# A change to a kernel

A Trainium2 kernel in raw Bass. Each change is traced through the code before it is run; then its result is given, and at the end why.

## The inputs

From the reference program:

~~~python
kernel_name = 'mk_seq_postln_d1_jaxref_r8_d99791'
_drawn_inputs = setup_inputs
def setup_inputs(seed: int=0):
    np.random.seed(seed)
    _w = jnp.asarray
    def _L0_attn_setup():
        import jax, jax.numpy as jnp
        import numpy as np
        D_MODEL = 128
        N_HEADS = 16
        HEAD_DIM = D_MODEL // N_HEADS
        SCALE = HEAD_DIM ** (-0.5)
        MIN_VAL = jnp.finfo(jnp.float32).min
        def _split_heads(y):
            B, T, _ = y.shape
            return y.reshape(B, T, N_HEADS, HEAD_DIM).transpose(0, 2, 1, 3)
        key = jax.random.key(seed)
        ks = jax.random.split(key, 7)
        B, T = (1, 256)
        s = D_MODEL ** (-0.5)
        return {'x': jax.random.normal(ks[0], (B, T, D_MODEL), dtype=jnp.float32), 'Wq': jax.random.normal(ks[1], (D_MODEL, D_MODEL), dtype=jnp.float32) * s, 'Wk1': jax.random.normal(ks[2], (D_MODEL, D_MODEL), dtype=jnp.float32) * s, 'Wk2': jax.random.normal(ks[3], (D_MODEL, D_MODEL), dtype=jnp.float32) * s, 'Wv': jax.random.normal(ks[4], (D_MODEL, D_MODEL), dtype=jnp.float32) * s, 'Wo': jax.random.normal(ks[5], (D_MODEL, D_MODEL), dtype=jnp.float32) * s, 'lambda_logit': jnp.zeros((N_HEADS,), dtype=jnp.float32)}
    _L0_attn_in = _L0_attn_setup()
    def _L0_ffn_setup():
        import jax, jax.numpy as jnp
        import numpy as np
        E = 8
        K = 2
        D = 128
        H = 4 * D
        EPS = 1e-05
        TEMP = 1.5
        key = jax.random.key(seed)
        ks = jax.random.split(key, 6)
        B, T = (2, 256)
        x = jax.random.normal(ks[0], (B, T, D), dtype=jnp.float32)
        gamma = jnp.ones((D,), dtype=jnp.float32)
        beta = jnp.zeros((D,), dtype=jnp.float32)
        router_w = jax.random.normal(ks[1], (E, D), dtype=jnp.float32) * 0.02
        W1 = jax.random.normal(ks[2], (E, D, H), dtype=jnp.float32) * 0.02
        W2 = jax.random.normal(ks[3], (E, H, D), dtype=jnp.float32) * 0.02
        return {'x': x, 'gamma': gamma, 'beta': beta, 'router_w': router_w, 'W1': W1, 'W2': W2}
    _L0_ffn_in = _L0_ffn_setup()
    _d = {'L0_attn_x': _L0_attn_in['x'], 'L0_attn_Wq': _L0_attn_in['Wq'], 'L0_attn_Wk1': _L0_attn_in['Wk1'], 'L0_attn_Wk2': _L0_attn_in['Wk2'], 'L0_attn_Wv': _L0_attn_in['Wv'], 'L0_attn_Wo': _L0_attn_in['Wo'], 'L0_attn_lambda_logit': _L0_attn_in['lambda_logit'], 'L0_ffn_gamma': _L0_ffn_in['gamma'], 'L0_ffn_beta': _L0_ffn_in['beta'], 'L0_ffn_router_w': _L0_ffn_in['router_w'], 'L0_ffn_W1': _L0_ffn_in['W1'], 'L0_ffn_W2': _L0_ffn_in['W2']}
    _x0 = _d['L0_attn_x']
    _d['L0_attn_x'] = jax.random.normal(jax.random.fold_in(jax.random.key(seed), 1), (8, 512, 128), dtype=_x0.dtype)
    del _x0
    return _d
def setup_inputs(seed=0):
    import zlib
    import numpy as np
    out = dict(_drawn_inputs(seed))
    spreads = {'L0_attn_lambda_logit': (0.0, 0.8), 'L0_ffn_gamma': (1.0, 0.6), 'L0_ffn_beta': (0.0, 0.8)}
    factors = {'L0_ffn_router_w': 8.0, 'L0_ffn_W1': 8.0, 'L0_ffn_W2': 8.0}
    for name, (base, spread) in spreads.items():
        noise = np.random.default_rng([zlib.crc32(name.encode()), seed]).standard_normal(out[name].shape)
        drawn = base * np.exp(spread * noise) if base else spread * noise
        out[name] = jnp.asarray(drawn.astype(out[name].dtype))
    for name, factor in factors.items():
        out[name] = (out[name] * factor).astype(out[name].dtype)
    return out
~~~

## The kernel

This version passes the check below. Parts that the changes do not touch are left out, as marked.

~~~python
import concourse.bass as bass
from concourse import mybir
from contextlib import ExitStack
FP32, BF16 = mybir.dt.float32, mybir.dt.bfloat16
INT32, UINT32 = mybir.dt.int32, mybir.dt.uint32
ALU, ACT, AX = mybir.AluOpType, mybir.ActivationFunctionType, mybir.AxisListType
B, T, D = 8, 512, 128
NH, HD = 16, 8
P = 128
NT = T // P
E, F = 8, 512
NF = F // P
TOP = 2
TILES = (TOP * T + E * (P - 1)) // P
CHUNKS = [range(c, min(c + NT, TILES)) for c in range(0, TILES, NT)]
QUAD = 4
NG = NH // QUAD
UNITS = NH * NT
WIDE = 512
STRIP = P // QUAD
SCALE = float(HD) ** -0.5
EPS, TEMP, DENOM_MIN = 1e-5, 1.5, 1e-6
MASKED = -1e30
CREDIT = 32
LAG_EXP = 1
LAG_DIFF = 4
LAG_TRANS = 6
LAG_COPY = LAG_TRANS + 1
LAG_ABS = 6
LAG_DEN = LAG_ABS + 1
LAG_PV = LAG_COPY + 1
LAG_SIDE = 1
EXP_RING, DIFF_RING = 8, 12
PAIR_CHUNKS = (((3, 0, 0),), ((2, 0, 0), (0, 0, 384)), ((1, 0, 0), (1, 1, 256)), ((3, 1, 0),), ((2, 1, 0), (0, 1, 384)))
PLACE_OF_TILE = {3: 0, 2: 1, 0: 2, 1: 3}
PAIRS = NH // 2
KINDS = len(PAIR_CHUNKS)
SLOTS = PAIRS * KINDS
GROUP = SLOTS // NG
SUM_SETS = {1: (0, 3, 1), 2: (3, 8, 4), 4: (4, 7, 1)}
SUM_SET_OF = (0, 0, 1, 2, 2)
PV_ORDER = (1, 3, 2, 0)
V_SLOT = 8
PV_STEPS = ((7, 0, ((1, 0), (1, 1))), (8, 0, ((3, 0), (3, 1))), (9, 0, ((3, 2), (3, 3), (2, 0))),
            (9, 1, ((2, 1), (2, 2))), (9, 2, ((0, 0),)))
SIDE, SIDE_LAST = {}, {}
LAST_SLOTS = {"den_T": 9, "divide": 9, "out_proj": 10, "norms": 12, "xn_T": 15, "logits": 16, "router_exp": 17, "count": 22, "place": 23, "scatter": 23, ("weights", 0): 24, ("weights", 1): 37, "sorted": 28}
POST_SLOTS = {"spread": 7, "den_T": 10, "divide": 10, "out_proj": 12, "norms": 17, "xn_T": 21, "logits": 23, "router_exp": 24, "count": 29, "place": 31, "sorted": 43, "norm3": 96, "finish": 98}
HIDDEN_SLOTS = (45, 46, 49, 51, 53, 55, 59, 60, 64, 66, 68, 70, 73, 75, 77)
EXPERT_SLOTS = (48, 50, 52, 54, 56, 58, 62, 63, 67, 69, 71, 73, 76, 77, 79)
WEIGHT_SLOTS = (41, 43, 45, 47, 49, 51, 55, 56, 61, 62, 62, 66, 69, 70, 70)
TURN_SLOTS = (44, 51, 58, 65)
Y_OUT_SLOTS = (57, 67, 76, 83)
SCATTER_SLOTS = (31, 32, 32, 34, 34, 35, 36, 37)
GATHER_SLOTS = (82, 83, 85, 85, 87, 88, 88, 90)
COMBINE_SLOTS = (86, 86, 88, 90, 91, 91, 91, 93)
STACK_SLOT = 33
WEIGHTS_AHEAD = 4
LATE_RING = EXP_RING + DIFF_RING // 2
LATE_AGAIN = WEIGHTS_AHEAD + LATE_RING
LATE = 2 * TILES - WEIGHTS_AHEAD
LATE_FIRST = 7
CLEAR_SLOT = 4
PARTS_SLOT = 7
PREP_SLOTS = (15, 18, 22, 23, 24)
def units_of(c):
    pair, kind = divmod(c, KINDS)
    first = pair * 2 * NT
    for t, second, col in PAIR_CHUNKS[kind]:
        yield t, pair, second, col, first + NT * second + PLACE_OF_TILE[t]
def head_of(pair, second):
    return NG * (2 * (pair % 2) + second) + pair // 2
def reductions(c):
    kind = c % KINDS
    units = list(units_of(c))
    if kind == 2:
        return [(0, 2, 256, units[0][4], NT)]
    return [(i, 1, (u[0] + 1) * P, u[4], 1) for i, u in enumerate(units)]
REDUCTIONS = [0]
EXPS = [0]
DVE_CHUNKS = (0, 5, 15, 20, 30, 33, 35)
SCALED = [0]
for _c in range(SLOTS):
    REDUCTIONS.append(REDUCTIONS[-1] + len(reductions(_c)))
    EXPS.append(EXPS[-1] + 2 * len(list(units_of(_c))))
    SCALED.append(SCALED[-1] + (0 if _c in DVE_CHUNKS else len(list(units_of(_c)))))
SETS = PAIRS * len(SUM_SETS)
def exps_done(c, k):
    return EXPS[c] + (EXPS[c + 1] - EXPS[c]) * (k + 1) // 2
def maxima_done(c, k):
    return 2 * REDUCTIONS[c] + (REDUCTIONS[c + 1] - REDUCTIONS[c]) * (k + 1)
def pv_done_for(c):
    last = {0: 3, 1: 0, 2: 1, 3: 3, 4: 0}[c % KINDS]
    return c // GROUP * NT + PV_ORDER.index(last) + 1
def _place(side, last):
    def put(slot, *task):
        side.setdefault(slot, []).append(task)
    for name, slot in POST_SLOTS.items():
        put(LAST_SLOTS.get(name, slot) if last else slot, "post", name)
    for name, slots in (("weights", WEIGHT_SLOTS), ("turn", TURN_SLOTS), ("hidden", HIDDEN_SLOTS),
                        ("expert", EXPERT_SLOTS), ("y_out", Y_OUT_SLOTS), ("scatter", SCATTER_SLOTS),
                        ("gather", GATHER_SLOTS), ("combine", COMBINE_SLOTS)):
        for i, slot in enumerate(slots):
            put(LAST_SLOTS.get((name, i), LAST_SLOTS.get(name, slot)) if last else slot, "post", name, i)
    if not last:
        for n, slot in enumerate(PREP_SLOTS):
            put(slot, "prep", ("x_T", "proj", "proj", "proj", "values")[n], max(n - 1, 0))
_place(SIDE, False)
_place(SIDE_LAST, True)
LAST_BODY = B + (max(SIDE) + 3) // SLOTS
ROUTE_STEPS, ROUTE_PLACES = 16, 4
ROUTE_SLOT, ROUTE_SLOT_LAST = (next(slot for slot in side for t in side[slot] if t[1] == "router_exp") + 1
                               for side in (SIDE, SIDE_LAST))
POST_TASKS = [t for s in sorted(SIDE) for t in SIDE[s] if t[0] == "post"]
PREP_TASKS = [t for s in sorted(SIDE) for t in SIDE[s] if t[0] == "prep"]
PSUM_TASKS = ("den_T", "out_proj", "xn_T", "logits", "count", "place", "turn", "hidden", "expert",
              "x_T", "proj", "values")
EXPERT_PSUM = ("turn", "hidden", "expert")
STORED = (0, 1, 2, 0, 1)
PARTS_STORED = (3, len(STORED), len(STORED))
WINDOWS = (0, 1, 2)
STACK = 3 * len(WINDOWS) * HD
class Signal:
    def __init__(self, sem, per_batch, step=1, credit=CREDIT):
        self.sem, self.per, self.step, self.credit = sem, per_batch, step, credit
    def after(self, batch, n):
        return max((batch * self.per + n) * self.step + self.credit, 1)
def build(nc, x, wqT, wk1T, wk2T, wvT, woT, lam, gamma, beta, rwT, w12, out):
    ctx = ExitStack()
    with ctx:
        def sb(name, shape, dt=FP32):
            return ctx.enter_context(nc.sbuf_tensor(name, shape, dt))
        def pb(name, shape):
            return ctx.enter_context(nc.psum_tensor(name, shape, FP32))
        signals = []
        def signal(name, per_batch, step=1):
            signals.append(Signal(ctx.enter_context(nc.semaphore(name)), per_batch, step))
            return signals[-1]
        def pool_dma(name, per_batch):
            return Signal(ctx.enter_context(nc.semaphore(name)), per_batch, 16, 0)
        ident = sb("ident", [P, P])
        ident_bf = sb("ident_bf", [P, P], BF16)
        causal_bf = sb("causal_bf", [P, P], BF16)
        ones_row = sb("ones_row", [1, P])
        minus_half = sb("minus_half", [P, 2, NT])
        rank = sb("rank", [P, NT, E])
        lam_row = sb("lam_row", [1, NH])
        lam_all = sb("lam_all", [P, NH])
        gamma_col, beta_col = sb("gamma_col", [P, 1]), sb("beta_col", [P, 1])
        wq_sb = sb("wq_sb", [P, 3, P])
        wv_sb, wo_sb = sb("wv_sb", [P, P]), sb("wo_sb", [P, P])
        rw_sb = sb("rw_sb", [P, E])
        before = sb("before", [P, P])
        ones = sb("ones", [P, P])
# ... lines 155 to 163 left out
        scratch = nc.dram_tensor("parts_dram", [3, NH, len(STORED), HD, T], BF16).ap()
        x_sorted = [nc.dram_tensor(f"x_sorted{i}_dram", [TILES * P, D], FP32).ap() for i in range(2)]
        y_dram = [nc.dram_tensor(f"y_sorted{i}_dram", [TILES * P, D], FP32).ap() for i in range(2)]
# ... lines 167 to 217 left out
        heads = pb("heads", [P, T])
        side = [pb(f"side{n}", [P, 512]) for n in range(2)]
        CONSTS = 20 + E
        weights_in = ctx.enter_context(nc.semaphore("weights_in"))
        sorted_cleared = ctx.enter_context(nc.semaphore("sorted_cleared"))
        consts_made = ctx.enter_context(nc.semaphore("consts_made"))
        lam_spread = ctx.enter_context(nc.semaphore("lam_spread"))
        lam_exp = ctx.enter_context(nc.semaphore("lam_exp"))
        lam_done = ctx.enter_context(nc.semaphore("lam_done"))
# ... lines 227 to 253 left out
        expert_psum = signal("expert_psum", len(CHUNKS) + 2 * TILES)
        counted = signal("counted", 1)
        placed = signal("placed", 6)
        scattered = pool_dma("scattered", TOP * NT)
        sorted_in = signal("sorted_in", len(CHUNKS), 16)
        turned = signal("turned", len(CHUNKS))
        weights_loaded = [signal(f"weights_loaded{i}", 1, 16) for i in range(WEIGHTS_AHEAD)]
        late_loaded = [ctx.enter_context(nc.semaphore(f"late_loaded{i}")) for i in range(LATE)]
        y_copied = signal("y_copied", TILES)
        y_sorted_out = [signal(f"y_sorted_out{i}", len(CHUNKS) // 2, 16) for i in range(2)]
        gathered = [pool_dma(f"gathered{i}", 1) for i in range(TOP * NT)]
        combined = signal("combined", TOP * NT)
        inv_spread = signal("inv_spread", 1)
        denT_copied = signal("denT_copied", 1)
        attnT_done = signal("attnT_done", 1)
        r1_done = signal("r1_done", 1)
        moments_done = signal("moments_done", 1)
        eps_added = signal("eps_added", 2)
        rstd_done = signal("rstd_done", 1)
        last_moments = signal("last_moments", 1)
        last_eps = signal("last_eps", 1)
        last_rstd = signal("last_rstd", 1)
        acc_set = signal("acc_set", 1)
        xh_done = signal("xh_done", 1)
        xnT_copied = signal("xnT_copied", 1)
        logit_step = signal("logit_step", 2)
        router_exp = signal("router_exp", 1)
        route_step = signal("route_step", ROUTE_STEPS)
        tanh_done = signal("tanh_done", TILES)
        hidden_done = signal("hidden_done", TILES)
        y_done = signal("y_done", 1)
        y_stored = signal("y_stored", 1, 16)
        def reader(task):
            name = task[1]
            return {
                "den_T": (denT_copied, 1), "out_proj": (r1_done, 1), "xn_T": (xnT_copied, 1),
                "logits": (logit_step, 2), "x_T": (xT_copied, 1), "values": (v_evacuated, 1),
                "proj": (rest_made, task[2] + 1) if name == "proj" else None,
                "count": (counted, 1), "place": (placed, 2),
                "turn": (turned, task[2] + 1) if name == "turn" else None,
                "hidden": (hidden_done, task[2] + 1) if name == "hidden" else None,
                "expert": (y_copied, task[2] + 1) if name == "expert" else None,
            }[name]
        def side_list(b, slot):
            for late in (2, 1, 0):
                table = SIDE_LAST if b - 1 - late == B - 1 else SIDE
                for task in table.get(slot + late * SLOTS, []):
                    n = b + 1 if task[0] == "prep" else b - 1 - late
                    if 0 <= n < B:
                        yield task, n
        wide = side + [scores[:, i, k, :] for i in range(2) for k in range(2)]
        bank_of, bank_waits, last_in = {}, {}, {}
        placed_in = 0
        for b in range(-1, LAST_BODY + 1):
            banks = len(wide) if b >= B else len(side)
            for slot in range(SLOTS):
                for task, n in side_list(b, slot):
                    if task[1] not in PSUM_TASKS:
                        continue
                    number = placed_in % banks
                    placed_in += 1
                    bank_of[n, task] = number
                    if number in last_in:
                        m, used = last_in[number]
                        bank_waits[n, task] = (*reader(used)[:1], m, reader(used)[1])
                    elif number >= len(side):
                        bank_waits[n, task] = (exp_done, B - 1, EXPS[SLOTS])
                    last_in[number] = (n, task)
        psum_count = {}
        for tasks in (POST_TASKS, PREP_TASKS):
            for experts in (False, True):
                chosen = [t for t in tasks if t[1] in PSUM_TASKS and (t[1] in EXPERT_PSUM) == experts]
                for n, t in enumerate(chosen):
                    psum_count[t] = n + 1
        late_of = [exps[:, i, :, :].rearrange("p k q -> p (k q)") for i in range(EXP_RING)] + \
            [diffT[:, i:i + 2, :].rearrange("p k q -> p (k q)") for i in range(0, DIFF_RING, 2)]
        def late(n, j):
            return (n - (B - 2)) * TILES + j
        def weights_of(n, j):
            place = late(n, j) % LATE_AGAIN
            if late(n, j) < WEIGHTS_AHEAD:
                return w12_sb[:, (n * TILES + j) % WEIGHTS_AHEAD, :]
            if place < WEIGHTS_AHEAD:
                return w12_sb[:, ((B - 2) * TILES + place) % WEIGHTS_AHEAD, :]
            return late_of[place - WEIGHTS_AHEAD]
        def psum_of(task):
            if task[1] in EXPERT_PSUM:
                return expert_psum
            return post_psum if task[0] == "post" else prep_psum
        def run(engine, body):
            body(-1, ())
            for b in range(B):
                body(b, ("attention",))
            body(B, ("trail",))
            for b in range(B + 1, LAST_BODY + 1):
                body(b, ())
        def chunks(b, stages, slot, lag):
            c = slot - lag
            if c >= 0:
                return [(b, c)] if "attention" in stages else []
            if "trail" in stages or ("attention" in stages and b):
                return [(b - 1, c + SLOTS)]
            return []
        def ring_e(n, c):
            return (n * SLOTS + c) % EXP_RING
        def ring_d(n, c):
            return (n * SLOTS + c) % DIFF_RING
        def diff_ready(n, c):
            by_dve = sum(i <= c for i in DVE_CHUNKS)
            made, count = (diff_dve_done, by_dve) if c in DVE_CHUNKS else (diff_done, c + 1 - by_dve)
            return made.sem, made.after(n, count)
        def earlier(n, c, by):
            return divmod(n * SLOTS + c - by, SLOTS)
        def task_bank(n, task):
            return wide[bank_of[n, task]] if (n, task) in bank_of else None
        def side_tasks(b, slot, lag=0):
            if slot < lag:
                b, slot = b - 1, slot + SLOTS
            for task, n in side_list(b, slot - lag):
                yield task, n, task_bank(n, task)
        def tiles(ap):
            return ap.rearrange("p (t d) -> p t d", t=NT)
        block = ctx.enter_context(nc.Block())
        @block.sync
        def _(sp):
            def rows(ap, b):
                return ap[b, :, :].rearrange("(t p) d -> p t d", p=P) if isinstance(b, int) else \
                    ap[bass.ds(b, 1), :, :].rearrange("o (t p) d -> p (o t) d", p=P)
# ... lines 382 to 389 left out
            def load_weights(n, j):
                i = n * TILES + j
                if late(n, j) < WEIGHTS_AHEAD:
                    m, used = divmod(i - WEIGHTS_AHEAD, TILES)
                    sp.wait_ge(expert_psum.sem, expert_psum.after(m, psum_count[("post", "expert", used)]))
                    loaded = weights_loaded[i % WEIGHTS_AHEAD].sem
                else:
                    loaded = late_loaded[late(n, j) - WEIGHTS_AHEAD]
                    if late(n, j) >= LATE_AGAIN:
                        used = late(n, j) - LATE_AGAIN
                        sp.wait_ge(expert_psum.sem, expert_psum.after(B - 2, psum_count[("post", "expert", used)]))
                    elif late(n, j) - WEIGHTS_AHEAD < EXP_RING:
                        sp.wait_ge(trans_done.sem, trans_done.after(B - 1, SLOTS))
                        sp.wait_ge(abs_done.sem, abs_done.after(B - 1, REDUCTIONS[SLOTS]))
# ... lines 404 to 407 left out
            def sorted_part(name, n, task):
                if name == "sorted":
                    sp.wait_ge(scattered.sem, scattered.after(n, TOP * NT))
                    sp.wait_ge(turned.sem, turned.after(n - 1, len(CHUNKS)))
                    for c in CHUNKS:
                        sp.dma_start(xg[:, c[0]:c[-1] + 1, :], pools(x_sorted[n % 2][c[0] * P:(c[-1] + 1) * P, :]))\
                          .then_inc(sorted_in.sem, 16)
                if name == "weights":
                    j = task[2]
                    if j == 0:
                        sp.wait_ge(placed.sem, placed.after(n, 6))
                    if late(n, j) < WEIGHTS_AHEAD:
                        load_weights(n, j)
                    elif n == B - 2 and j == WEIGHTS_AHEAD:
                        for ahead in range(WEIGHTS_AHEAD, TILES):
                            load_weights(n, ahead)
                    elif n == B - 1 and j == 0:
                        for ahead in range(LATE_FIRST):
                            load_weights(n, ahead)
                    elif n == B - 1 and j == 1:
                        for ahead in range(LATE_FIRST, TILES):
                            load_weights(n, ahead)
                if name == "y_out":
# ... lines 431 to 434 left out
                    sp.dma_start(pools(y_dram[n % 2][c[0] * P:(c[-1] + 1) * P, :]), y_sorted[:, task[2] % 2, 0:len(c), :])\
                      .then_inc(y_sorted_out[task[2] % 2].sem, 16)
                if name == "finish":
                    sp.wait_ge(y_done.sem, y_done.after(n, 1))
                    sp.dma_start(rows(out, n), y_out[:, :, :]).then_inc(y_stored.sem, 16)
            def parts_part(n, z):
                sp.wait_ge(lo_made.sem, lo_made.after(n, z + 1))
                for g in range(NG):
                    sp.wait_ge(stack_in[g].sem, stack_in[g].after(n - 1, 3 * len(WINDOWS)))
                for slot, part in enumerate(STORED[:PARTS_STORED[z]]):
                    sp.dma_start(scratch[z, :, slot, :, :], parts[:, z, part, :]).then_inc(parts_out[z].sem, 16)
            def stack_part(n, g):
                sp.wait_ge(score_done.sem, score_done.after(n - 1, 2 * (g + 1) * GROUP))
                for z in range(3):
                    sp.wait_ge(parts_out[z].sem, parts_out[z].after(n, PARTS_STORED[z]))
                    for i, window in enumerate(WINDOWS):
                        slot = window if z else 0
                        sp.dma_start(stack[3 * HD * i:3 * HD * (i + 1), z, g * QUAD:(g + 1) * QUAD, :],
                                     scratch[z, g:NH:NG, slot:slot + 3, :, :].rearrange("h s d t -> (s d) h t"))\
                          .then_inc(stack_in[g].sem, 16)
            def body(b, stages):
                for slot in range(SLOTS):
# ... lines 457 to 466 left out
                    for task, n, _ in side_tasks(b, slot):
                        if task[0] == "post":
                            sorted_part(task[1], n, task)
                    for task, n, _ in side_tasks(b, slot, PARTS_SLOT):
# ... lines 471 to 483 left out
        def _(pool):
# ... lines 485 to 511 left out
            def body(b, stages):
                for slot in range(SLOTS):
                    for n, c in chunks(b, stages, slot, LAG_DIFF):
                        pair, kind = divmod(c, KINDS)
                        ring = ring_e(n, c)
                        count = pair * len(SUM_SETS) + SUM_SET_OF[kind] + 1
                        if kind in (0, 2, 3):
                            last = [k for k in SUM_SETS if SUM_SET_OF[k] == SUM_SET_OF[kind]][0]
# ... lines 520 to 527 left out
                        if c in DVE_CHUNKS:
                            continue
                        pool.wait_ge(lam_l1_done.sem, lam_l1_done.after(n, count))
                        pool.wait_ge(inv_l2_done.sem, inv_l2_done.after(n, count))
                        for t, _, _, col, i in units_of(c):
                            w = (t + 1) * P
# ... lines 534 to 539 left out
                    for task, n, bank in side_tasks(b, slot, 2 * LAG_SIDE):
                        name = task[1]
                        if name == "proj":
# ... lines 543 to 547 left out
                            nc.gpsimd.tensor_tensor(parts[:, z, 2, :], rest[:, :], parts[:, z, 1, :],
                                                    ALU.subtract).then_inc(lo_made.sem, 1)
                        if name == "scatter":
                            i = task[2]
                            if i == 0:
# ... lines 553 to 559 left out
                        if name == "gather":
# ... lines 561 to 565 left out
                            nc.gpsimd.indirect_dma_start(
                                y_back[:, i, :], None, y_dram[n % 2][:, :],
                                bass.IndirectOffsetOnAxis(ap=place_int[:, n % 2, i:i + 1], axis=0)).then_inc(gathered[i].sem, 16)
                        if name == "out_proj":
                            pool.wait_ge(moments_done.sem, moments_done.after(n, 1))
                            nc.gpsimd.tensor_scalar(var_eps[:, 0, :], mv[:, 0, :, 1], EPS, 0.25, ALU.add, ALU.mult)\
# ... lines 572 to 575 left out
                            nc.gpsimd.tensor_tensor(rstd[:, 0:2, :], var_eps[:, 0:2, :], minus_half[:, 0:2, :], ALU.pow)\
                                .then_inc(rstd_done.sem, 1)
                        if name == "norm3":
                            pool.wait_ge(last_moments.sem, last_moments.after(n, 1))
                            nc.gpsimd.tensor_scalar(var_eps[:, 2, :], mv[:, 1, :, 1], EPS, None, ALU.add)\
# ... lines 581 to 587 left out
        def _(act):
            act.wait_ge(lam_spread, 1)
            nc.scalar.activation(lam_all[:, :], side[0][:, 0:NH], ACT.Exp, scale=-1.0).then_inc(lam_exp, 1)
            def body(b, stages):
                for slot in range(SLOTS):
                    for k in range(2):
                        for n, c in chunks(b, stages, slot, LAG_EXP):
# ... lines 595 to 601 left out
                            act.wait_ge(max_done.sem, max_done.after(n, maxima_done(c, k)))
                            for i, (t, _, _, col, place) in enumerate(units_of(c)):
                                w = (t + 1) * P
                                nc.scalar.activation(exps[:, ring, k, col:col + w], scores[:, c % 2, k, col:col + w],
                                                     ACT.Exp, bias=neg_max[:, c % 2, k, i:i + 1],
                                                     accum_out=sums[:, k, place:place + 1]).then_inc(exp_done.sem, 1)
                        for n, c in chunks(b, stages, slot, LAG_COPY) if k == 0 else ():
                            m, used = earlier(n, c, DIFF_RING)
# ... lines 610 to 613 left out
                    for task, n, bank in side_tasks(b, slot):
# ... lines 615 to 625 left out
                        if name == "values":
                            act.wait_ge(psum_of(task).sem, psum_of(task).after(n, psum_count[task]))
                            act.wait_ge(v_copied.sem, v_copied.after(n - 1, 1))
                            nc.scalar.activation(v_next[:, :, :], tiles(bank[:, :]), ACT.Copy)\
                                .then_inc(v_evacuated.sem, 1)
                        if name == "den_T":
                            act.wait_ge(psum_of(task).sem, psum_of(task).after(n, psum_count[task]))
                            nc.scalar.activation(denT[:, :], bank[:, :], ACT.Copy).then_inc(denT_copied.sem, 1)
                        if name == "xn_T":
                            act.wait_ge(psum_of(task).sem, psum_of(task).after(n, psum_count[task]))
                            act.wait_ge(post_psum.sem, post_psum.after(n - 1, psum_count[("post", "logits")]))
                            nc.scalar.activation(xnT[:, :], bank[:, :], ACT.Identity, bias=beta_col[:, 0:1],
                                                 scale=gamma_col[:, 0:1]).then_inc(xnT_copied.sem, 1)
                        if name == "router_exp":
                            act.wait_ge(logit_step.sem, logit_step.after(n, 2))
                            act.wait_ge(route_step.sem, route_step.after(n - 1, ROUTE_STEPS))
                            nc.scalar.activation(route_exp[:, :, :], route_in[:, :, :], ACT.Exp, scale=1.0 / TEMP)\
                                .then_inc(router_exp.sem, 1)
                        if name == "turn":
                            c = CHUNKS[task[2]]
                            act.wait_ge(psum_of(task).sem, psum_of(task).after(n, psum_count[task]))
                            m, used = divmod(n * len(CHUNKS) + task[2] - 2, len(CHUNKS))
                            act.wait_ge(expert_psum.sem, expert_psum.after(m, psum_count[("post", "hidden", CHUNKS[used][-1])]))
                            nc.scalar.activation(xgT[:, task[2] % 2, 0:len(c), :],
                                                 bank[:, 0:len(c) * P].rearrange("p (j q) -> p j q", q=P), ACT.Identity,
# ... lines 651 to 667 left out
        def _(dve):
# ... lines 669 to 676 left out
            def moments(i, src):
                for t in range(NT):
                    nc.vector.bn_stats(stats[:, i, t, :], src[:, t, :])
                nc.vector.drain()
                for t in range(NT):
                    last = nc.vector.bn_aggr(mv[:, i, t, :], stats[:, i, t, :])
                return last
            def normalise(dst, src, i, scale):
                for t in range(NT):
                    last = nc.vector.tensor_scalar(dst[:, t, :], src[:, t, :], mv[:, i, t, 0:1],
                                                   rstd[:, scale, t:t + 1], ALU.subtract, ALU.mult)
                return last
            def route(b, stages, slot, place):
                k = ROUTE_PLACES * (slot - (ROUTE_SLOT_LAST if b == B else ROUTE_SLOT)) + place
                if not 0 < b <= B or not 0 <= k < ROUTE_STEPS:
                    return
                n = b - 1
                def over_experts(a):
                    return a.unsqueeze(2).broadcast_to([P, NT, E])
                second = k >= 9
                left = (hit[:, 3, :, :] if second else probs[:, :, :])
                if k == 0:
                    dve.wait_ge(router_exp.sem, router_exp.after(n, 1))
                    i = nc.vector.tensor_reduce(route_inv[:, :], route_exp[:, :, :], AX.X, ALU.add)
                else:
# ... lines 702 to 726 left out
            def body(b, stages):
                for slot in range(SLOTS):
# ... lines 729 to 737 left out
                    for task, n, bank in side_tasks(b, slot, LAG_SIDE):
# ... lines 739 to 747 left out
                        if name == "spread":
                            dve.wait_ge(den_done.sem, den_done.after(n, 4))
                            dve.wait_ge(post_psum.sem, post_psum.after(n - 1, psum_count[("post", "den_T")]))
                            by_head = inv_den[:, :].rearrange("p (g k s) -> p k g s", g=NG, s=NT)
                            for t in range(NT):
# ... lines 753 to 755 left out
                            last.then_inc(inv_spread.sem, 1)
                        if name == "divide":
                            dve.wait_ge(denT_copied.sem, denT_copied.after(n, 1))
                            dve.wait_ge(pv_done.sem, pv_done.after(n, NG * NT))
                            nc.vector.scalar_tensor_tensor(out=attnT[:, :], in0=heads[:, :], scalar=-1.0,
                                                           in1=denT[:, :], op0=ALU.mult, op1=ALU.mult)\
                                .then_inc(attnT_done.sem, 1)
                        if name == "out_proj":
                            dve.wait_ge(psum_of(task).sem, psum_of(task).after(n, psum_count[task]))
                            dve.wait_ge(res_loaded.sem, res_loaded.after(n, 1))
# ... lines 766 to 768 left out
                            moments(0, r1).then_inc(moments_done.sem, 1)
                        if name == "norms":
                            dve.wait_ge(rstd_done.sem, rstd_done.after(n, 1))
                            normalise(x1_twice[:, n % 2, :, :], r1, 0, 0).then_inc(acc_set.sem, 1)
                            if n:
                                dve.wait_ge(scattered.sem, scattered.after(n - 1, TOP * NT))
                            normalise(xh[:, :, :], r1, 0, 1).then_inc(xh_done.sem, 1)
                        if name == "logits":
                            dve.wait_ge(psum_of(task).sem, psum_of(task).after(n, psum_count[task]))
                            logits = bank[:, 0:NT * E].rearrange("p (t e) -> p t e", t=NT)
                            nc.vector.tensor_reduce(route_max[:, :], logits, AX.X, ALU.max)\
                                .then_inc(logit_step.sem, 1)
                            dve.wait_ge(logit_step.sem, logit_step.after(n, 1))
                            nc.vector.tensor_tensor(route_in[:, :, :], logits,
                                                    route_max[:, :].unsqueeze(2).broadcast_to([P, NT, E]),
                                                    ALU.subtract).then_inc(logit_step.sem, 1)
                        if name == "count":
                            dve.wait_ge(psum_of(task).sem, psum_of(task).after(n, psum_count[task]))
                            nc.vector.tensor_tensor(full[:, :, :], place_sb[:, :, :],
                                                    bank[0:E, 0:1].unsqueeze(2).broadcast_to([E, NT, P]), ALU.is_lt)\
                                .then_inc(counted.sem, 1)
                        if name == "place":
                            dve.wait_ge(psum_of(task).sem, psum_of(task).after(n, psum_count[task]))
                            nc.vector.tensor_tensor(place_of[:, :, :], hit[:, 0:TOP, :, :].rearrange("p k t e -> p k (t e)"),
# ... lines 793 to 812 left out
                        if name == "hidden":
# ... lines 814 to 816 left out
                            m, used = divmod(i - 2, TILES)
                            dve.wait_ge(expert_psum.sem, expert_psum.after(m, psum_count[("post", "expert", used)]))
                            nc.vector.scalar_tensor_tensor(out=hT[:, i % 2, :, :].rearrange("p f q -> p (f q)"),
                                                           in0=tanh_sb[:, i % 2, :], scalar=1.0, in1=bank[:, :],
                                                           op0=ALU.add, op1=ALU.mult).then_inc(hidden_done.sem, 1)
                        if name == "combine":
                            i = task[2]
                            t = i % NT
# ... lines 825 to 830 left out
                            nc.vector.scalar_tensor_tensor(
                                out=acc[:, t, :], in0=y_back[:, i, :], scalar=gates[:, n % 2, i // NT, t:t + 1],
                                in1=acc[:, t, :] if i >= NT else x1_twice[:, n % 2, t, :],
                                op0=ALU.mult, op1=ALU.add).then_inc(combined.sem, 1)
                        if name == "norm3":
                            dve.wait_ge(combined.sem, combined.after(n, TOP * NT))
                            moments(1, acc).then_inc(last_moments.sem, 1)
                        if name == "finish":
                            dve.wait_ge(y_stored.sem, y_stored.after(n - 1, 1))
                            dve.wait_ge(last_rstd.sem, last_rstd.after(n, 1))
# ... lines 841 to 848 left out
                    for n, c in chunks(b, stages, slot, LAG_EXP + 2):
                        pair, kind = divmod(c, KINDS)
                        if c in DVE_CHUNKS:
                            (t, _, second, _, i), ring = next(units_of(c)), ring_e(n, c)
                            h = head_of(pair, second)
                            count = DVE_CHUNKS.index(c) + 1
                            dve.wait_ge(exp_done.sem, exp_done.after(n, EXPS[c + 1]))
                            dve.wait_ge(inv_l2_done.sem, inv_l2_done.after(n, pair * len(SUM_SETS) + SUM_SET_OF[kind] + 1))
                            nc.vector.tensor_scalar(coef[:, i:i + 1], sums[:, 0, i:i + 1], lam_all[:, h:h + 1],
                                                    inv_l2[:, i:i + 1], ALU.mult, ALU.mult)\
                                .then_inc(coef_done.sem, 1)
                            dve.wait_ge(coef_done.sem, coef_done.after(n, count))
                            nc.vector.scalar_tensor_tensor(out=diff[:, ring, :], in0=exps[:, ring, 1, :],
                                                           scalar=coef[:, i:i + 1], in1=exps[:, ring, 0, :],
                                                           op0=ALU.mult, op1=ALU.subtract).then_inc(diff_dve_done.sem, 1)
                    route(b, stages, slot, 1)
                    for n, c in chunks(b, stages, slot, 0):
                        m, used = earlier(n, c, 2)
                        dve.wait_ge(exp_done.sem, exp_done.after(m, EXPS[used + 1]))
                        for k in range(2):
                            dve.wait_ge(score_done.sem, score_done.after(n, 2 * c + k + 1))
                            for i, many, w, _, _ in reductions(c):
                                col = PAIR_CHUNKS[c % KINDS][i][2]
                                nc.vector.tensor_reduce(
                                    neg_max[:, c % 2, k, i:i + many],
                                    scores[:, c % 2, k, col:col + many * w].rearrange("p (i w) -> p i w", w=w),
                                    AX.X, ALU.max, negate=True).then_inc(max_done.sem, 1)
                    route(b, stages, slot, 2)
                    route(b, stages, slot, 3)
                    for n, c in chunks(b, stages, slot, LAG_ABS):
                        dve.wait_ge(*diff_ready(n, c))
                        for i, many, w, place, step in reductions(c):
                            col = PAIR_CHUNKS[c % KINDS][i][2]
                            nc.vector.tensor_reduce(
                                abs_sum[:, place:place + (many - 1) * step + 1:step],
                                diff[:, ring_e(n, c), col:col + many * w].rearrange("p (i w) -> p i w", w=w),
                                AX.X, ALU.add, apply_absolute_value=True).then_inc(abs_done.sem, 1)
                    for n, c in chunks(b, stages, slot, LAG_DEN):
                        if (c + 1) % (SLOTS // 2) == 0:
# ... lines 888 to 901 left out
        def _(pe):
            pe.wait_ge(weights_in, 9 * 16)
            pe.wait_ge(consts_made, CONSTS)
            nc.tensor.matmul(side[0][:, 0:NH], ones_row[:, :], lam_row[:, :], start=True, stop=True)\
                .then_inc(lam_spread, 1)
            pe.wait_ge(lam_done, 2)
            def side_task(task, n, bank):
# ... lines 909 to 916 left out
                if name == "proj":
                    pe.wait_ge(xT_copied.sem, xT_copied.after(n, 1))
                    last = nc.tensor.matmul(bank[:, :], wq_sb[:, task[2], :], xT[:, :], start=True, stop=True)
                if name == "values":
                    pe.wait_ge(xT_copied.sem, xT_copied.after(n, 1))
                    for t in range(NT):
                        last = nc.tensor.matmul(bank[:, t * P:(t + 1) * P], xT[:, t * P:(t + 1) * P], wv_sb[:, :],
                                                start=True, stop=True)
                if name == "den_T":
                    pe.wait_ge(inv_spread.sem, inv_spread.after(n, 1))
                    for t in range(NT):
                        last = nc.tensor.transpose(bank[:, t * P:(t + 1) * P],
                                                   inv_wide[:, t, :, :].rearrange("p h d -> p (h d)"), ident[:, :])
                if name == "out_proj":
                    pe.wait_ge(attnT_done.sem, attnT_done.after(n, 1))
                    for t in range(NT):
                        last = nc.tensor.matmul(bank[:, t * P:(t + 1) * P], attnT[:, t * P:(t + 1) * P], wo_sb[:, :],
                                                start=True, stop=True)
                if name == "xn_T":
                    pe.wait_ge(xh_done.sem, xh_done.after(n, 1))
                    for t in range(NT):
                        last = nc.tensor.transpose(bank[:, t * P:(t + 1) * P], xh[:, t, :], ident[:, :])
                if name == "logits":
                    pe.wait_ge(xnT_copied.sem, xnT_copied.after(n, 1))
                    for t in range(NT):
                        last = nc.tensor.matmul(bank[:, t * E:(t + 1) * E], xnT[:, t * P:(t + 1) * P], rw_sb[:, :],
                                                start=True, stop=True)
                if name == "count":
                    pe.wait_ge(route_step.sem, route_step.after(n, ROUTE_STEPS - 1))
                    for t in range(NT):
                        last = nc.tensor.matmul(bank[0:E, 0:1], hit[:, 2, t, :], ones[:, 0:1],
                                                start=(t == 0), stop=(t == NT - 1))
                if name == "place":
                    pe.wait_ge(counted.sem, counted.after(n, 1))
                    nc.tensor.matmul(bank[:, 0:NT * E], before[:, :], hit[:, 2, :, :], start=True, stop=False)
                    for s in range(1, NT):
                        nc.tensor.matmul(bank[:, s * E:NT * E], ones[:, :], hit[:, 2, 0:NT - s, :], start=False, stop=False)
                    for k in range(NT):
                        nc.tensor.matmul(bank[:, 0:NT * E], full[:, k, :], start_sb[:, 0:NT, :],
                                         start=False, stop=(k == NT - 1))
                    for k in range(NT):
                        last = nc.tensor.matmul(bank[:, NT * E:(NT + 1) * E], full[:, k, :], start_sb[:, NT, :],
# ... lines 959 to 964 left out
                if name == "hidden":
                    j = task[2]
                    i = n * TILES + j
                    pe.wait_ge(turned.sem, turned.after(n, j // NT + 1))
                    if late(n, j) >= WEIGHTS_AHEAD:
                        pe.wait_ge(late_loaded[late(n, j) - WEIGHTS_AHEAD], 16)
                    else:
                        loaded = weights_loaded[i % WEIGHTS_AHEAD]
                        pe.wait_ge(loaded.sem, loaded.after(i // WEIGHTS_AHEAD, 1))
                    for f in range(NF):
                        last = nc.tensor.matmul(bank[:, f * P:(f + 1) * P], weights_of(n, j)[:, f * P:(f + 1) * P], xgT[:, j // NT % 2, j % NT, :],
                                                start=True, stop=True)
                if name == "expert":
                    j = task[2]
# ... lines 979 to 984 left out
            def body(b, stages):
                for slot in range(SLOTS):
                    for n, c in chunks(b, stages, slot, 0):
# ... lines 988 to 991 left out
                        for k in range(2):
                            pe.wait_ge(exp_done.sem, exp_done.after(m, exps_done(used, k)))
                            ends = []
                            for t, pair, second, col, _ in units_of(c):
                                w = (t + 1) * P
                                h = QUAD * g + 2 * (pair % 2) + second
                                nc.tensor.matmul(scores[:, c % 2, k, col:col + w], stack[:, 0, h, t * P:(t + 1) * P],
                                                 stack[:, 1 + k, h, 0:w], start=not ends, stop=False, skip_group_check=True)
                                ends.append((col + w) // P - 1)
                            blocks = scores[:, c % 2, k, :].rearrange("p (i q) -> p i q", q=P)
                            step = max(ends[-1] - ends[0], 1)
                            last = nc.tensor.matmul(blocks[:, ends[0]:ends[-1] + 1:step, :], ident_bf[:, :],
                                                    causal_bf[:, :].unsqueeze(1).broadcast_to([P, len(ends), P]),
                                                    start=False, stop=True, skip_group_check=True)
                            last.then_inc(score_done.sem, 1)
                    for task, n, bank in side_tasks(b, slot):
                        if (n, task) in bank_of:
                            side_task(task, n, bank)
                    for place, late, pieces in PV_STEPS:
                        for n, c in chunks(b, stages, slot, LAG_PV + late):
                            if c % GROUP != place:
# ... lines 1013 to 1038 left out
def kernel(**inputs):
# ... lines 1040 to 1053 left out
    for name, value in laid.items():
        arrays[f"{name}_dram"] = np.ascontiguousarray(value)
        args.append(nc.dram_tensor(f"{name}_dram", value.shape, FP32, kind="ExternalInput").ap())
    args.append(nc.dram_tensor("o_dram", (B, T, D), FP32, kind="ExternalOutput").ap())
# ... lines 1058 to 1061 left out
~~~

## The check

Each version is built for the chip and then run in the instruction-level simulator with its race detector on. The run must end, and the outputs must be finite and agree with the reference within bounds. A version can fail by a data race, a semaphore race, a deadlock, NaN or inf, wrong values, a read of memory that it has not written, or a refusal by the build. The simulator fills memory that was never written with NaN and refuses most reads of bytes that still belong to an earlier tile. The race detector takes semaphore waits and drains, with what follows from them, as order. Queue order serves between TensorE's matmuls and transposes, except in the row-tile case below; on another engine it does not order a compute instruction's write after an earlier compute instruction's read, whatever the distance. It also counts as data races, when nothing orders them, two engines on one PSUM bank and 32-partition quadrant, reads included; two matmuls from different row tiles of one tiling mode into one bank and quadrant; and two Pool instructions in which different Q7 cores both read or both write the same 16 partitions, the cores being counted from each operand's start partition. A wait on an engine's compute instruction covers its earlier compute instructions. Most reads of SBUF or PSUM bytes last written under another tensor's name are refused, padding included.

## Change 1, to the kernel above

~~~diff
--- before.py
+++ after.py
@@ -43,8 +43,9 @@
 V_SLOT = 8
 PV_STEPS = ((7, 0, ((1, 0), (1, 1))), (8, 0, ((3, 0), (3, 1))), (9, 0, ((3, 2), (3, 3), (2, 0))),
             (9, 1, ((2, 1), (2, 2))), (9, 2, ((0, 0),)))
-SIDE, SIDE_LAST = {}, {}
-LAST_SLOTS = {"den_T": 9, "divide": 9, "out_proj": 10, "norms": 12, "xn_T": 15, "logits": 16, "router_exp": 17, "count": 22, "place": 23, "scatter": 23, ("weights", 0): 24, ("weights", 1): 37, "sorted": 28}
+SIDE, SIDE_NEXT, SIDE_LAST = {}, {}, {}
+NEXT_SLOTS = {("combine",0):58,("combine",1):59,("combine",2):60,("combine",3):61,("combine",4):63,("combine",5):65,("combine",6):66,("combine",7):67,"norm3":69,"finish":71}
+LAST_SLOTS = {("weights", 1): 44}
 POST_SLOTS = {"spread": 7, "den_T": 10, "divide": 10, "out_proj": 12, "norms": 17, "xn_T": 21, "logits": 23, "router_exp": 24, "count": 29, "place": 31, "sorted": 43, "norm3": 96, "finish": 98}
 HIDDEN_SLOTS = (45, 46, 49, 51, 53, 55, 59, 60, 64, 66, 68, 70, 73, 75, 77)
 EXPERT_SLOTS = (48, 50, 52, 54, 56, 58, 62, 63, 67, 69, 71, 73, 76, 77, 79)
@@ -59,7 +60,7 @@
 LATE_RING = EXP_RING + DIFF_RING // 2
 LATE_AGAIN = WEIGHTS_AHEAD + LATE_RING
 LATE = 2 * TILES - WEIGHTS_AHEAD
-LATE_FIRST = 7
+LATE_FIRST = 5
 CLEAR_SLOT = 4
 PARTS_SLOT = 7
 PREP_SLOTS = (15, 18, 22, 23, 24)
@@ -92,21 +93,22 @@
 def pv_done_for(c):
     last = {0: 3, 1: 0, 2: 1, 3: 3, 4: 0}[c % KINDS]
     return c // GROUP * NT + PV_ORDER.index(last) + 1
-def _place(side, last):
+def _place(side, moved):
     def put(slot, *task):
         side.setdefault(slot, []).append(task)
     for name, slot in POST_SLOTS.items():
-        put(LAST_SLOTS.get(name, slot) if last else slot, "post", name)
+        put(moved.get(name, slot), "post", name)
     for name, slots in (("weights", WEIGHT_SLOTS), ("turn", TURN_SLOTS), ("hidden", HIDDEN_SLOTS),
                         ("expert", EXPERT_SLOTS), ("y_out", Y_OUT_SLOTS), ("scatter", SCATTER_SLOTS),
                         ("gather", GATHER_SLOTS), ("combine", COMBINE_SLOTS)):
         for i, slot in enumerate(slots):
-            put(LAST_SLOTS.get((name, i), LAST_SLOTS.get(name, slot)) if last else slot, "post", name, i)
-    if not last:
+            put(moved.get((name, i), moved.get(name, slot)), "post", name, i)
+    if moved is not LAST_SLOTS:
         for n, slot in enumerate(PREP_SLOTS):
             put(slot, "prep", ("x_T", "proj", "proj", "proj", "values")[n], max(n - 1, 0))
-_place(SIDE, False)
-_place(SIDE_LAST, True)
+_place(SIDE, {})
+_place(SIDE_NEXT, NEXT_SLOTS)
+_place(SIDE_LAST, LAST_SLOTS)
 LAST_BODY = B + (max(SIDE) + 3) // SLOTS
 ROUTE_STEPS, ROUTE_PLACES = 16, 4
 ROUTE_SLOT, ROUTE_SLOT_LAST = (next(slot for slot in side for t in side[slot] if t[1] == "router_exp") + 1
@@ -296,7 +298,7 @@
             }[name]
         def side_list(b, slot):
             for late in (2, 1, 0):
-                table = SIDE_LAST if b - 1 - late == B - 1 else SIDE
+                table = {B - 1: SIDE_LAST, B - 2: SIDE_NEXT}.get(b - 1 - late, SIDE)
                 for task in table.get(slot + late * SLOTS, []):
                     n = b + 1 if task[0] == "prep" else b - 1 - late
                     if 0 <= n < B:
~~~

### Trace

1. Hunks in order.
   - Tables: `SIDE_NEXT` is added. `NEXT_SLOTS` moves `combine` 0..7 to 58..67, `norm3` to 69 and `finish` to 71. `LAST_SLOTS` shrinks to `("weights", 1): 44`.
   - `LATE_FIRST` goes from 7 to 5, which changes how the late weight loads are split on the sync queue (`late_loaded`, `exps`, `diffT`).
   - `_place` takes a dictionary. Prep tasks are omitted only for `LAST_SLOTS`.
   - `side_list` picks `SIDE_LAST` for batch 7, `SIDE_NEXT` for batch 6 and `SIDE` otherwise. This reaches every engine, the PSUM bank map and the semaphores `gathered`, `combined`, `last_moments`, `last_rstd`, `y_done`.

2. Constants. `SLOTS` = 8 * 5 = 40. `TILES` = (1024 + 1016) // 128 = 15, in four chunks. A post task of batch n at slot s falls in body n + 1 + s // 40, local slot s % 40. `LAST_BODY` = 8 + 101 // 40 = 10, unchanged, since `max(SIDE)` is still 98.

3. Does `_place` still build sound tables? `moved.get((name, i), moved.get(name, slot))` with an empty dictionary returns the plain slot, so `SIDE` is unchanged. `SIDE_NEXT` keeps its prep tasks, but for body 7 at late 0 they give n = 8, which `0 <= n < B` drops. `SIDE_LAST` has none. `POST_TASKS` and `PREP_TASKS` come from `SIDE`, so the `psum_count` values hold. Closed.

4. Does the router follow the last batch's move? `router_exp` now sits at 24 in both tables, so `ROUTE_SLOT_LAST` = `ROUTE_SLOT` = 25. Sixteen steps at four per slot occupy slots 25 to 28, and the `count` matmul is at 29, with `pe.wait_ge(route_step.sem, ...)`. The order is consistent.

5. Batch 7's weights. `weights` 0 moves from 24 to 41 (body 9, slot 1), `weights` 1 to 44 (body 9, slot 4). late(7, j) = 15 + j and `LATE_AGAIN` = 4 + 8 + 6 = 18.
   - The first load covers j = 0..4, late 15..19. Late 18 and 19 reuse places 0 and 1 and wait for `expert` 0 and 1 of batch 6, at slots 48 and 50 of that batch, in body 8.
   - The second load covers j = 5..14, late 20..29. It waits for batch 6's experts 2..11, the last at slot 76, still body 8.
   - The split runs over 0..4 and 5..14 with no gap or repeat, so each `late_loaded` gets its 16. Part of `load_weights` is left out. The printed waits close the reuse of the `w12_sb` places and name no later event.

6. Bank map. It is a walk over `side_list`, and the moved `combine`, `norm3` and `finish` are not in `PSUM_TASKS`, so batch 6's bank users do not move. Batch 7's users return to ordinary slots. `bank_waits` is rebuilt from the same walk, and `bank_of` is keyed by batch and task. Nothing stale stays there.

7. Batch 6 on the vector engine. `side_tasks(b, slot, LAG_SIDE)` has lag 1.
   - `combine` 0 at slot 58 runs in body 8, local slot 19; `combine` 7 at 67 runs in local slot 28.
   - `norm3` at 69 runs in local slot 30, with `dve.wait_ge(combined.sem, combined.after(n, TOP * NT))`.
   - `hidden` 6 at slot 59 is local slot 20, and `hidden` 14 at slot 77 is local slot 38, both behind `combine` 0 on the same queue.

8. Who supplies `y_back[:, i, :]`? `combine` reads it, and the only printed writer is the Pool indirect DMA, `.then_inc(gathered[i].sem, 16)`. `GATHER_SLOTS` starts at 82 and `NEXT_SLOTS` has no gather entry. With lag 2, batch 6's gather 0 is issued in body 9, local slot 4. In the old table `combine` 0 at slot 86 came after it: body 9, local slot 7. Now it comes 25 local slots before it.

9. Can Pool reach that gather without the vector engine passing the combines? Pool also runs batch 6's `norm3`, at slot 69 with lag 2, which is body 8, local slot 31. Its first line is `pool.wait_ge(last_moments.sem, last_moments.after(n, 1))`. That increment follows `moments(1, acc)`, in the vector engine's `norm3`, behind all eight combines. So Pool waits at body 8, slot 31 for the combines, and the gathers for them lie further down Pool's own queue.

10. Does `combine` wait for the gather? Lines 825 to 830, which hold its waits, are left out. The diff does not touch them. `gathered[i]` is a semaphore per place whose increment signals the data of `y_back[:, i, :]`, and the combine is the only printed reader. With the wait at batch 6's count, `combine` 0 blocks at body 8, slot 19. The count cannot be met by an earlier batch: `pool_dma` gives credit 0, `after(6, 1)` = 7 * 16 = 112, and batches 0..5 supply 96.

11. Independent second chain. The gather takes all of `y_dram[0]` as its indexed source for batch 6, and the last chunk there needs expert 14, whose operand needs `hidden` 14 from the vector engine at local slot 38, behind the blocked `combine` 0. Sync's `finish` of batch 6, at 71, waits `y_done` in body 8 too, ahead of the `y_out` at slots 76 and 83. Three queues therefore have the wait ahead of the work that would satisfy it.

12. Could the run fail before this? Bodies up to 7 use the plain table for batches 0..5, and their combines stay behind their gathers. The first changed order on a queue is batch 6's in body 8. If the left-out lines had no `gathered` wait, the same spot would instead be an unordered read of `y_back` or stale data, but the passing code would then have raced already.

13. Weighing. The table, router, weight and bank checks close on printed lines. Batch 6's combines, norm and finish are placed before its gathers, and before its remaining hidden and expert work. The forecast is a cyclic wait between the vector engine at `combine` 0 (112 needed, 96 present) and Pool at `last_moments`, on every schedule. Wrong values or a race are remote alternatives.

Verdict before the run: it deadlocks (chance of passing: 2 in 100).

### Result

The version deadlocked.

~~~text
DeadlockException: Deadlock detected!
simulate(): machine quiescent with 23 timeline(s) still parked — deadlock:
  Core 0: PL waits for DVE, DVE waits for PL.
  Core 0: PL is stuck at I-5418 (TensorScalarPtr, kernel.py:582): last_moments (Sem193) is 38 and must be >= 39. DVE I-15032 (BNStatsAggregate, kernel.py:684) would add 1, but comes 61 instructions after I-14929, where DVE is stuck; 1 more instruction would add to it.
  Core 0: DVE is stuck at I-14929 (EventSemaphore, just before kernel.py:833): gathered0 (Sem177) is 96 and must be >= 112. PL I-5454 (DMACopy, kernel.py:568) would add 16, but comes 22 instructions after I-5418, where PL is stuck; 1 more instruction would add to it.
  Core 0: ACT is stuck at I-9940 (EventSemaphore, just before kernel.py:666): expert_psum (Sem138) is 253 and must be >= 254. PE I-22814 (Matmult, kernel.py:983) would add 1, but
~~~

## Trying a fix

Steps 8 to 10 found this fault: DVE holds `gathered0` at 96 of 112 before `combine` 0, while PL at I-5418 holds `last_moments` at 38 of 39, 22 instructions before its gather. `NEXT_SLOTS` must place batch 6's combines, `norm3` and `finish` behind the gathers at 82 to 90.

~~~diff
--- before.py
+++ after.py
@@ -45,5 +45,5 @@
             (9, 1, ((2, 1), (2, 2))), (9, 2, ((0, 0),)))
 SIDE, SIDE_NEXT, SIDE_LAST = {}, {}, {}
-NEXT_SLOTS = {("combine",0):58,("combine",1):59,("combine",2):60,("combine",3):61,("combine",4):63,("combine",5):65,("combine",6):66,("combine",7):67,"norm3":69,"finish":71}
+NEXT_SLOTS = {("combine",0):83,("combine",1):84,("combine",2):86,("combine",3):86,("combine",4):88,("combine",5):89,("combine",6):89,("combine",7):91,"norm3":93,"finish":95}
 LAST_SLOTS = {("weights", 1): 44}
 POST_SLOTS = {"spread": 7, "den_T": 10, "divide": 10, "out_proj": 12, "norms": 17, "xn_T": 21, "logits": 23, "router_exp": 24, "count": 29, "place": 31, "sorted": 43, "norm3": 96, "finish": 98}
~~~

Each combine of batch 6 now lies one table slot after its gather, and Pool reaches `norm3` at 93 only after gather 7 at 90. Hidden 14, expert 14 and the last `y_out` also come before the combines. The separate table and its earlier tail remain. The new risk is a buffer reuse in left-out lines that counted on the ordinary slots, or a fault in batch 7's moved weights hidden so far; both look small. Chance of passing: 86 in 100.

The patched version passed the check.

The run confirms that batch 6's combines, `norm3` and `finish` behind the gathers end the deadlock, and that the rest of the change passes with them; nothing was run on a chip. The patch cures the fault. It gives up the tail's place in body 8: the combines keep 2 to 4 slots over the ordinary table, `norm3` and `finish` 3. No hunk was tested alone.

## Why change 1 failed

The deciding rule is that each engine's queue runs in order, so a wait must not stand ahead of the work that leads to its own increment. The code and the message show it, and the Trainium skill's "Debugging Trainium Hangs" lists unsatisfiable semaphore waits as a cause of hangs. Before the change, the ordinary table kept the combines at 86 to 93 and `norm3` at 96. A chip would hang too (not run).

The trace in hindsight. The forecast was right, by the real cause. Steps 8 to 10 decided it.

Step 5: "the last at slot 76" is false. `EXPERT_SLOTS[11]` is 73; 76 belongs to expert 12. Both are in body 8.

Step 12: "The first changed order on a queue is batch 6's in body 8" is false. Batch 7's `den_T` moves from local slot 9 to 10 in body 8, which puts it behind batch 6's `expert` 1 (slot 50) on the TensorE queue, before local slot 19.

Step 10 rested on the left-out lines 825 to 830; the message settles that the wait exists. Step 12's fallback leaned on the passing code. Step 11's second chain is not named as a cycle in the printed part of the message, and the gather's own wait in it likely stands in left-out lines. In the patched version `combine` 0 at 83 follows `hidden` 14 at 77, and `finish` at 95 follows `y_out` at 83, so the chain is absent.

To carry over. When a schedule table moves a consumer such as `combine` or `norm3` earlier, compute each engine's body and local slot, lag included, for the task that feeds it. Then check that no engine's queue holds a wait ahead of work that the awaited increment needs, directly or through other engines; here Pool's wait on the consumer stood ahead of its own gather.
